# Two-cut Mamba and MoE kernel: B/C row load schedule for the first chunk, parity of the activation double buffer, and bank numbering of the tail's products

A Trainium2 kernel in raw Bass for eight cores, reviewed for correctness before it was run.

## The reference

~~~python
import numpy as np
import jax
import jax.numpy as jnp
def _softmax(x, axis=-1):
    return jax.nn.softmax(x, axis=axis)
def _gelu(x):
    return jax.nn.gelu(x, approximate=True)
def _silu(x):
    return jax.nn.silu(x)
def _sigmoid(x):
    return jax.nn.sigmoid(x)
def _layernorm(x, axis=-1, eps=1e-5):
    m = jnp.mean(x, axis=axis, keepdims=True)
    v = jnp.var(x, axis=axis, keepdims=True)
    return (x - m) / jnp.sqrt(v + eps)
def _scatter_add(tgt, idx, src, axis=0):
    return tgt.at[idx].add(src)
def _segment_sum(src, seg, n):
    return jax.ops.segment_sum(src, seg, n)
kernel_name = 'mk_seq_postln_d1_jaxref_1024_51e3da'
def setup_inputs(seed: int = 0):
    np.random.seed(seed)
    _w = jnp.asarray
    def _L0_attn_setup():
        import jax, jax.numpy as jnp
        import numpy as np
        from jax import lax
        BATCH, LENGTH, D_MODEL = (2, 2048, 1024)
        D_STATE, D_CONV, D_INNER = (16, 4, 2048)
        key = jax.random.key(seed)
        ks = jax.random.split(key, 9)
        s = 0.02
        return {'x': jax.random.normal(ks[0], (BATCH, LENGTH, D_MODEL), jnp.float32), 'W_in': jax.random.normal(ks[1], (D_MODEL, 2 * D_INNER), jnp.float32) * s, 'conv_w': jax.random.normal(ks[2], (D_INNER, 1, D_CONV), jnp.float32) * s, 'conv_b': jax.random.normal(ks[3], (D_INNER,), jnp.float32) * s, 'W_xproj': jax.random.normal(ks[4], (D_INNER, 2 * D_STATE), jnp.float32) * s, 'W_dt': jax.random.normal(ks[5], (D_INNER, D_INNER), jnp.float32) * s, 'b_dt': jax.random.normal(ks[6], (D_INNER,), jnp.float32) * s, 'A_log': jnp.log(jnp.arange(1, D_STATE + 1, dtype=jnp.float32)), 'D_param': jnp.ones((D_INNER,), jnp.float32), 'W_out': jax.random.normal(ks[7], (D_INNER, D_MODEL), jnp.float32) * s}
    _L0_attn_in = _L0_attn_setup()
    def _L0_ffn_setup():
        import jax, jax.numpy as jnp
        import numpy as np
        TOP_K = 2
        key = jax.random.key(seed)
        ks = jax.random.split(key, 8)
        B, S, D = (2, 2048, 1024)
        N_r, N_s = (16, 2)
        u = jax.random.normal(ks[0], (B, S, D), dtype=jnp.float32)
        centroids = jax.random.normal(ks[1], (N_r, D), dtype=jnp.float32)
        expert_biases = jnp.zeros((N_r,), dtype=jnp.float32)
        Wr = jax.random.normal(ks[2], (N_r, D, D), dtype=jnp.float32) * (1.0 / np.sqrt(D))
        br = jax.random.normal(ks[3], (N_r, D), dtype=jnp.float32) * 0.01
        Ws = jax.random.normal(ks[4], (N_s, D, D), dtype=jnp.float32) * (1.0 / np.sqrt(D))
        bs = jax.random.normal(ks[5], (N_s, D), dtype=jnp.float32) * 0.01
        return {'u': u, 'centroids': centroids, 'expert_biases': expert_biases, 'Wr': Wr, 'br': br, 'Ws': Ws, 'bs': bs}
    _L0_ffn_in = _L0_ffn_setup()
    _d = {
        "L0_attn_x": _L0_attn_in["x"],
        "L0_attn_W_in": _L0_attn_in["W_in"],
        "L0_attn_conv_w": _L0_attn_in["conv_w"],
        "L0_attn_conv_b": _L0_attn_in["conv_b"],
        "L0_attn_W_xproj": _L0_attn_in["W_xproj"],
        "L0_attn_W_dt": _L0_attn_in["W_dt"],
        "L0_attn_b_dt": _L0_attn_in["b_dt"],
        "L0_attn_A_log": _L0_attn_in["A_log"],
        "L0_attn_D_param": _L0_attn_in["D_param"],
        "L0_attn_W_out": _L0_attn_in["W_out"],
        "L0_ffn_centroids": _L0_ffn_in["centroids"],
        "L0_ffn_expert_biases": _L0_ffn_in["expert_biases"],
        "L0_ffn_Wr": _L0_ffn_in["Wr"],
        "L0_ffn_br": _L0_ffn_in["br"],
        "L0_ffn_Ws": _L0_ffn_in["Ws"],
        "L0_ffn_bs": _L0_ffn_in["bs"],
    }
    _x0 = _d["L0_attn_x"]
    _d["L0_attn_x"] = jax.random.normal(jax.random.fold_in(jax.random.key(seed), 1), (4, 4096, 1024), dtype=_x0.dtype)
    del _x0
    return _d
def reference(L0_attn_x, L0_attn_W_in, L0_attn_conv_w, L0_attn_conv_b, L0_attn_W_xproj, L0_attn_W_dt, L0_attn_b_dt, L0_attn_A_log, L0_attn_D_param, L0_attn_W_out, L0_ffn_centroids, L0_ffn_expert_biases, L0_ffn_Wr, L0_ffn_br, L0_ffn_Ws, L0_ffn_bs):
    def _L0_attn_ref(x, W_in, conv_w, conv_b, W_xproj, W_dt, b_dt, A_log, D_param, W_out):
        import jax, jax.numpy as jnp
        import numpy as np
        from jax import lax
        BATCH, LENGTH, D_MODEL = (2, 2048, 1024)
        D_STATE, D_CONV, D_INNER = (16, 4, 2048)
        B, L, _ = x.shape
        x_and_res = x @ W_in
        xi, res = jnp.split(x_and_res, 2, axis=-1)
        xc = lax.conv_general_dilated(xi.transpose(0, 2, 1), conv_w, window_strides=(1,), padding=[(D_CONV - 1, 0)], feature_group_count=D_INNER, dimension_numbers=('NCH', 'OIH', 'NCH')) + conv_b[None, :, None]
        xi = jax.nn.silu(xc.transpose(0, 2, 1))
        BC = xi @ W_xproj
        Bm, Cm = jnp.split(BC, 2, axis=-1)
        delta = jax.nn.softplus(xi @ W_dt + b_dt)
        A = -jnp.exp(A_log)
        def step(h, inp):
            u_i, d_i, B_i, C_i = inp
            dA = jnp.exp(d_i[:, None, :] * A[None, :, None])
            h = h * dA + d_i[:, None, :] * B_i[:, :, None] * u_i[:, None, :]
            y_i = jnp.sum(h * C_i[:, :, None], axis=1)
            return (h, y_i)
        h0 = jnp.zeros((B, D_STATE, D_INNER), xi.dtype)
        xs = (xi.transpose(1, 0, 2), delta.transpose(1, 0, 2), Bm.transpose(1, 0, 2), Cm.transpose(1, 0, 2))
        _, ys = lax.scan(step, h0, xs)
        y = ys.transpose(1, 0, 2) + xi * D_param
        y = y * jax.nn.silu(res)
        return y @ W_out
    def _L0_ffn_ref(u, centroids, expert_biases, Wr, br, Ws, bs):
        import jax, jax.numpy as jnp
        import numpy as np
        TOP_K = 2
        N_r = centroids.shape[0]
        N_s = Ws.shape[0]
        raw_scores = jnp.einsum('bsd,ed->bse', u, centroids)
        s = jax.nn.softmax(raw_scores + expert_biases, axis=-1)
        topk_vals, topk_idx = jax.lax.top_k(s, TOP_K)
        g_topk = jnp.sum(jax.nn.one_hot(topk_idx, N_r, dtype=s.dtype) * topk_vals[..., None], axis=-2)
        xe = jnp.einsum('bsd,eod->bseo', u, Wr) + br
        routed = jnp.einsum('bse,bseo->bso', g_topk, xe)
        shared = (jnp.einsum('bsd,eod->bso', u, Ws) + jnp.sum(bs, axis=0)) / N_s
        return u + routed + shared
    x = L0_attn_x
    x = _layernorm(x + _L0_attn_ref(x, L0_attn_W_in, L0_attn_conv_w, L0_attn_conv_b, L0_attn_W_xproj, L0_attn_W_dt, L0_attn_b_dt, L0_attn_A_log, L0_attn_D_param, L0_attn_W_out), axis=-1)
    x = _layernorm(x + _L0_ffn_ref(x, L0_ffn_centroids, L0_ffn_expert_biases, L0_ffn_Wr, L0_ffn_br, L0_ffn_Ws, L0_ffn_bs), axis=-1)
    return x
~~~

## The kernel before

This version deadlocked:

~~~text
DeadlockException: Deadlock detected!
simulate(): machine quiescent with 5 timeline(s) still parked — deadlock:
  core 0 I-10394: parked on SemWait { wait: SyncWait { sync_type: semaphore, id: 133, ant_name: Some("s_bcw"), wait_mode: sem_ge_imm, wait_value: Some(32), wait_reg: None }, receive_overhead_ns: 0 }
  core 0 I-16275: parked on SemWait { wait: SyncWait { sync_type: semaphore, id: 115, ant_name: Some("s_wdt0"), wait_mode: sem_ge_imm, wait_value: Some(32), wait_reg: None }, receive_overhead_ns: 12 }
  core 0 I-43620: parked on SemWait { wait: SyncWait { sync_type: semaphore, id: 125, ant_name: Some("s_mm"), wait_mode: sem_ge_imm, wait_value: Some(63), wait_reg: None }, receive_overhead_ns: 4 }
  core 0 I-443: parked on SemWait { wait: SyncWait { sync_type: semaphore, id: 167, ant_name: Some("s_ya"), wait_mode: sem_ge_imm, wait_value: Some(51), wait_reg: None }, receive_overhead_ns: 8 }
  core 0 I-66879: parked on SemWait { wait: SyncWait { sync_type: semaphore, id: 153, ant_name: Some("s_dA"), wait_mode: sem_ge_imm, wait_value: Some(57), wait_reg: None }, receive_overhead_ns: 11 }
  Core 0: SP waits for an instruction of its own.
  The program has branches, so an instruction said to be still to come may never run.
  Core 0: SP is stuck at I-10394 (EventSemaphore, just before kernel.py:583): s_bcw (Sem133) is 16 and must be >= 32. SP I-10406 (DMACopy, kernel.py:565) would add 16, but comes 12 instructions after this wait, on the same engine; 25 more instructions would add to it.
[cut]
~~~

Parts that the change does not touch are left out, as marked.

~~~python
import contextlib
import numpy as np
import concourse.bass as bass
import concourse.mybir as mybir
from concourse.bass_utils import run_bass_kernel_spmd
F32 = mybir.dt.float32
BF16 = mybir.dt.bfloat16
I32 = mybir.dt.uint32
ALU = mybir.AluOpType
AF = mybir.ActivationFunctionType
AX = mybir.AxisListType
D = 1024
C2 = 2048
NST = 16
TV = 4096
TA = 256
KALL = TV // TA
KCUT = 11
QC = 4
QW = QC * TA
NSTEP = 4 * NST
CT = C2 // 128
NEXP = 16
EPS = 1e-5
NFIX = 16
SW = 20
NPRE = 8
NXT = 8
NBAS = 14
NU2T = 12
SHLAG = 9
NX = 3
NCV = 2
NDT = 2
NB = 7
LAG = 3
LAGY = 2
NCOMB = 1
ND = 6
DEPTH = {"x": NX, "cv": NCV, "dt": NDT}
POOL_N = (1, 6, 11)
class Cut:
    def __init__(self, PK, NK, RB, QT):
        self.PK, self.NK, self.RB, self.QT = PK, NK, RB, QT
        self.NT = (NK - PK) * TA // 128
        self.NBLK = (2 * self.NT * 128 - NEXP) // RB + NEXP
        self.NTHR = self.NT * 128 // RB + 1
FIRST = Cut(0, KCUT, 384, 9)
SECOND = Cut(KCUT, KALL, 256, 20)
NTM = max(c.NT for c in (FIRST, SECOND))
NBM = max(c.NBLK for c in (FIRST, SECOND))
NKT = max(NEXP + c.NTHR + c.NBLK for c in (FIRST, SECOND))
XROWS = max(c.NBLK * c.RB for c in (FIRST, SECOND))
ZROWS = max(c.RB for c in (FIRST, SECOND))
# ... lines 55 to 62 left out
def build_nc():
# ... lines 64 to 66 left out
    dm = lambda n, s, t, k="ExternalInput": nc.dram_tensor(n, s, t, kind=k).ap()
# ... lines 68 to 103 left out
    sb = lambda n, s, t: es.enter_context(nc.sbuf_tensor(n, s, t))
# ... lines 105 to 113 left out
    PP = es.enter_context(nc.psum_tensor("PP", [128, 4096], F32))
    pb = [PP[:, i * 512:(i + 1) * 512] for i in range(8)]
    RA = sb("RA", [128, 16384], F32)
    esF = contextlib.ExitStack()
    sf = lambda n, s, t: esF.enter_context(nc.sbuf_tensor(n, s, t))
# ... lines 119 to 199 left out
    YB = PP[:, 2 * QW:3 * QW]
    quarter = lambda buf, qd: buf[:, qd * QW:(qd + 1) * QW]
    S = lambda n: es.enter_context(nc.semaphore(n))
# ... lines 203 to 284 left out
    s_sh = S("s_sh")
    s_b2 = S("s_b2")
    s_sc = S("s_sc")
    s_wl = [S(f"s_wl{i}") for i in range(3)]
# ... lines 289 to 304 left out
    wbf = {"x": wbx, "cv": wbc, "dt": wbd}
    def programs(cut):
        PK, NK, NT, RB, NBLK, NTHR = cut.PK, cut.NK, cut.NT, cut.RB, cut.NBLK, cut.NTHR
        NQ, NR0, NS = 4 * NK, PK * NSTEP, NK * NSTEP
        DOFF = (2 - 4 * (NK - 1)) % ND
        T0 = PK * TA
        JT = RB // 128
        NCLR = NBLK + NBLK - NFIX
        NSP = max(0, NT - NBAS)
        GROUPS = [range(t, min(t + 4, NT)) for t in range(0, NT, 4)]
        NG = len(GROUPS)
        LASTORDER = list(range(NSP, NT)) + list(range(NSP))
        def is_real(k):
            return k >= PK
        LATE = {4: 3, 5: 4, 6: 7, 7: 8, 8: 18, 9: 19, 10: 23, 11: 24, 12: 34, 13: 35, 14: 39, 15: 40}
        def shift(k):
            return 14 if k == 0 else 0
        def bc_step(k):
            if k + 1 >= PK:
                return 49 if k == 0 else 38
            return 30 + shift(k)
        def cast_steps(k):
            return (45, 47) if k == 0 else (22, 36)
        def dt_step(k, c):
            if k + 1 >= PK:
                return 50 + (11 * c) // 16 if k == 0 else 39 + (23 * c) // 16
            return 46 + c if k == 0 else 32 + (29 * c) // 16
        def stage_at(k, s):
            out = []
            if k == 0:
                out += [("dt", 0, c) for c in LATE if LATE[c] == s]
            if k + 1 < NK:
                f = s - shift(k)
                if f % 3 == 0 and 0 <= f < 24:
                    out.append(("xi", k + 1, f // 3))
                if f % 3 == 2 and 0 <= f < 26:
                    out.append(("cv", k + 1, f // 3))
                if s == bc_step(k):
                    out.append(("bc", k + 1, 0))
                for c in range(CT):
                    if s == dt_step(k, c) and not (k < 0 and c in LATE):
                        out.append(("dt", k + 1, c))
            if k >= 1 and is_real(k) and s % 3 == 1 and s < 24:
                out.append(("rs", k, s // 3))
            if k < 0 and is_real(0) and s >= 46 and s % 2 == 0 and s < 62:
                out.append(("rs", 0, (s - 46) // 2))
            return out
        def weight_of(key):
            kind, k, p = key
            if kind == "xi":
                return ("x", p)
            if kind == "rs":
                return ("x", 8 + p)
            if kind == "cv":
                return ("cv", p)
# ... lines 360 to 382 left out
        USE, SLOT, LAST, AT = number_stages()
# ... lines 384 to 406 left out
        def u_cast(e, k):
            if is_real(k):
                e.wait_ge(s_xibr, 4 * (k - PK + 1))
            else:
                e.wait_ge(s_xib, 4 * (k + 1))
        def product_done(e, r):
            if on_pool(r):
                e.wait_ge(s_yp, n_pool(r))
            else:
                e.wait_ge(s_ym, n_dve(r))
        def buffer_free(e, st):
# ... lines 418 to 424 left out
        def bank(key):
            return pb[6 + USE[key] % 2]
        def pool_front(ge):
            def load_x(k):
                if k >= 2:
                    key = ("rs", k - 2, 7) if is_real(k - 2) else ("xi", k - 2, 7)
                    ge.wait_ge(s_mm, USE[key] + 1)
                ge.dma_start(
# ... lines 433 to 435 left out
            def cast_weights(key):
                r, i = weight_of(key)
                j, dep = SLOT[key], DEPTH[weight_of(key)[0]]
                if j >= dep:
                    ge.wait_ge(s_mm, USE[LAST[(r, j - dep)]] + 1)
                    ge.wait_ge(s_wst[r][j % dep], 16 * (j // dep))
                ge.dma_start(out=wslot[r][j % dep], in_=wsrc[r][i]).then_inc(s_wc[r][j % dep], 16)
            def cast_u(k, half):
                if k >= 1:
                    ge.wait_ge(s_mm, USE[("dt", k - 1, CT - 1)] + 1)
                for qd in (2 * half, 2 * half + 1):
                    ge.wait_ge(s_u, 4 * k + qd + 1)
                    ge.tensor_copy(quarter(xib, qd), quarter(u_b[k % 2], qd)).then_inc(s_xibr, 1)
            def product(st):
                r, n = st - NR0, st % NST
                ge.wait_ge(s_scan, st + 1)
                ge.wait_ge(s_car, st + 1)
                ge.tensor_tensor(ct3(hb[st % NB][:]), ct3(hb[st % NB][:]),
                                 bcl[n][:, TA:2 * TA].rearrange("p (o t) -> p o t", o=1)
                                 .broadcast_to([128, QC, TA]), ALU.mult).then_inc(s_yp, 1)
            def prepare(q):
                k, qd = q // 4, q % 4
                ge.wait_ge(s_d, q + 1)
                ge.wait_ge(s_u, q + 1)
                if q >= 2:
                    ge.wait_ge(s_dbu, NST * (q - 1))
                    ge.wait_ge(s_hc, q - 1)
                ge.tensor_tensor(du[q % 2][:], d_of(q), quarter(u_b[k % 2], qd),
                                 ALU.mult).then_inc(s_du, 1)
                d0 = ct3(d_of(q))[:, :, 0:1].rearrange("p c o -> p o c")
                ge.tensor_tensor(nc4(zt[q % 2][:]), d0.broadcast_to([128, NST, QC]),
                                 negA[:].rearrange("p (n o) -> p n o", o=1).broadcast_to([128, NST, QC]),
                                 ALU.mult).then_inc(s_z, 1)
            def carry_in(q):
                k, qd = q // 4, q % 4
                ge.wait_ge(s_e, q + 1)
                if q >= 4:
                    ge.wait_ge(s_car, NST * (q - 3))
                ge.wait_ge(s_b0[k % 2], 16 * (k // 2 + 1))
                ge.wait_ge(s_du, q + 1)
                if q >= 1:
                    ge.wait_ge(s_hc, q)
                w = slice(qd * NST * QC, (qd + 1) * NST * QC)
                ge.tensor_tensor(zt[q % 2][:], zt[q % 2][:], carry[:, w], ALU.mult).then_inc(s_pb, 1)
                du0 = ct3(du[q % 2][:])[:, :, 0:1].rearrange("p c o -> p o c")
                ge.tensor_tensor(nc4(wt[:]), du0.broadcast_to([128, NST, QC]),
                                 b0t[k % 2][:].rearrange("p (n o) -> p n o", o=1)
                                 .broadcast_to([128, NST, QC]), ALU.mult).then_inc(s_pb, 1)
                ge.wait_ge(s_pb, 2 * (q + 1))
                if q >= 2:
                    ge.wait_ge(s_pad, NST * (q - 1))
                ge.tensor_tensor(hc[q % 2][:], zt[q % 2][:], wt[:], ALU.add).then_inc(s_hc, 1)
            def tail_weights(i):
                if i == 0:
# ... lines 490 to 492 left out
                if i == 3:
                    ge.wait_ge(s_ws, 16)
                    ge.dma_start(out=wst.rearrange("p (a c) -> (p a) c", c=D),
                                 in_=Wsx[1].rearrange("p (a c) -> (p a) c", c=D),
                                 accum_op=ALU.add, max_dma_last_dim=4096).then_inc(s_ws, 16)
                if i == 5:
                    ge.wait_ge(s_ws, 32)
# ... lines 500 to 521 left out
            for st in range(NS):
# ... lines 523 to 530 left out
                if PK > 0 and k == 3 and s % 8 == 4:
                    ge.dma_start(out=wbx[8 + s // 8], in_=W_inx[8 + s // 8]).then_inc(s_wres, 16)
                if PK <= k + 1 < NK and s in cast_steps(k):
                    cast_u(k + 1, cast_steps(k).index(s))
                if s == 40 and k + 2 < NK:
                    load_x(k + 2)
                ge.wait_ge(s_bc[n], 16 * (k + 1))
                ge.wait_ge(s_du, q + 1)
                buffer_free(ge, st)
                ge.tensor_tensor(ct3(hb[st % NB][:])[:, :, 1:TA], ct3(du[q % 2][:])[:, :, 1:TA],
                                 bcl[n][:, 1:TA].rearrange("p (o t) -> p o t", o=1)
                                 .broadcast_to([128, QC, TA - 1]), ALU.mult).then_inc(s_dbu, 1)
# ... lines 543 to 546 left out
                if q + 1 < NQ:
                    if n == (11 if k == 0 else 6):
                        prepare(q + 1)
                    if n == 15:
# ... lines 551 to 554 left out
        def sp_front(sy):
            sy.dma_start(out=colt[:], in_=cols).then_inc(s_const, 16)
            sy.dma_start(out=sid128[:], in_=id128f).then_inc(s_const, 16)
            sy.dma_start(out=cwt, in_=convw).then_inc(s_const, 16)
            sy.dma_start(out=ktab[:], in_=ktabh.broadcast_to([128, NKT])).then_inc(s_k1, 16)
            sy.dma_start(out=pcol[:], in_=pcolh).then_inc(s_k1, 16)
            sy.dma_start(out=ebt[:], in_=eb.rearrange("(o n) -> o n", o=1)
                         .broadcast_to([128, NEXP])).then_inc(s_k1, 16)
            def store_bc(k):
                sy.wait_ge(s_ev, USE[("bc", k, 0)] + 1)
                sy.dma_start(out=bc_hbm[k], in_=bcst[k % 2][:]).then_inc(s_bcw, 16)
                sy.dma_start(out=b0_hbm[k].rearrange("(n o) -> n o", o=1),
                             in_=bcst[k % 2][0:NST, 0:1]).then_inc(s_b0w, 16)
            def load_b0(k):
                sy.wait_ge(s_b0w, 16 * (k + 1))
                if k >= 2:
                    sy.wait_ge(s_hc, 4 * (k - 1))
                sy.dma_start(out=b0t[k % 2][:], in_=b0_hbm[k:k + 1, :].broadcast_to([128, NST])
                             ).then_inc(s_b0[k % 2], 16)
            def load_bc(k, n):
                sy.wait_ge(s_bcw, 16 * (k + 1))
                if k >= 1:
                    last = (k - 1) * NSTEP + 3 * NST + n
                    if last >= NR0:
                        product_done(sy, last - NR0)
                    else:
                        sy.wait_ge(s_dbu, last + 1)
                if is_real(k):
                    sy.dma_start(
                        out=bcl[n][:].rearrange("p (j t) -> p j t", t=TA),
                        in_=bc_hbm[k].rearrange("(j n) t -> n j t", n=NST)[n:n + 1]
                        .broadcast_to([128, 2, TA])).then_inc(s_bc[n], 16)
                else:
                    sy.dma_start(out=bcl[n][:, 0:TA],
                                 in_=bc_hbm[k][n:n + 1, :].broadcast_to([128, TA])
                                 ).then_inc(s_bc[n], 16)
            def store_g(q):
                r = q - 4 * PK
                sy.wait_ge(s_g, r + 1)
                sy.dma_start(out=quarter(g_sp[q // 4], q % 4), in_=g_b[r % 2][:]).then_inc(s_gst[r % 2], 16)
            def keep_weights(key):
                r, i = weight_of(key)
# ... lines 597 to 599 left out
            def load_weights(key):
                r, i = weight_of(key)
                j, dep = SLOT[key], DEPTH[weight_of(key)[0]]
                before = LAST[(r, j - dep)]
                sy.wait_ge(s_mm, USE[before] + 1)
                if before[1] == 0:
                    sy.wait_ge(s_wst[r][j % dep], 16 * (j // dep))
                if key[0] == "rs" and PK > 0:
# ... lines 608 to 636 left out
            def clear_rows(i):
                sy.wait_ge(s_zt, 48)
                if i < NBLK:
                    sy.dma_start(out=xs[i * RB:(i + 1) * RB, :], in_=zb16[0:RB, :]).then_inc(s_xz, 16)
                else:
                    b = NFIX + i - NBLK
                    sy.dma_start(out=ys[b * RB:(b + 1) * RB, :], in_=zb32[0:RB, :]).then_inc(s_xz, 16)
            for st in range(NS):
# ... lines 645 to 650 left out
                if k >= 2 and s % 8 == 5 and 8 * (k - 2) + s // 8 < NCLR:
                    clear_rows(8 * (k - 2) + s // 8)
                if k == NK - 1 and s == 40:
                    sy.wait_ge(s_mm, len(USE))
                    sy.wait_ge(s_ev, len(USE))
# ... lines 656 to 660 left out
                    sy.wait_ge(s_du, NQ - 4)
                    sy.wait_ge(s_g, 4 * (NK - PK - 1))
                    for t in range(NPRE):
                        sy.dma_start(out=bas(t), in_=xN[T0 + t * 128:T0 + (t + 1) * 128, :]
                                     ).then_inc(s_xt[t % NXT], 16)
                        if t == 0:
                            load_g(sy, 0)
                            load_g(sy, 1)
                for key in issue.get((k, s), []):
                    load_weights(key)
                if k + 1 < NK:
                    if s == bc_step(k) + 2:
                        store_bc(k + 1)
                    if s == bc_step(k) + 4:
                        load_b0(k + 1)
                    if s >= 49:
                        load_bc(k + 1, s - 49)
                if s == 0 and k >= 1:
                    load_bc(k, NST - 1)
                if n == 2 and q - 1 >= 4 * PK:
                    store_g(q - 1)
            store_g(NQ - 1)
        def pe_front(te):
            def run(key):
                kind, k, p = key
                i = USE[key]
                if i >= 2:
                    te.wait_ge(s_ev, i - 1)
                b = bank(key)
                if kind in ("xi", "rs"):
                    j = SLOT[key]
                    te.wait_ge(s_x[k % 2], 16 * (k // 2 + 1))
# ... lines 693 to 699 left out
                    mm.then_inc(s_mm, 1)
                if kind == "cv":
                    j = SLOT[key]
                    te.wait_ge(s_ev, USE[("xi", k, p)] + 1)
# ... lines 704 to 711 left out
                    mm.then_inc(s_mm, 1)
                if kind == "bc":
                    te.wait_ge(s_wxp, 16)
                    u_cast(te, k)
# ... lines 716 to 747 left out
            mm.then_inc(s_bits, 1)
            for k in range(-1, NK):
                for s in range(NSTEP):
                    for key in stage_at(k, s):
# ... lines 752 to 755 left out
        def act_front(se):
# ... lines 757 to 760 left out
            def evac(key):
                kind, k, p = key
                i = USE[key]
                b = bank(key)
                se.wait_ge(s_mm, i + 1)
                if kind == "xi":
                    if k >= 1:
                        se.wait_ge(s_mm, USE[("cv", k - 1, p)] + 1)
                        se.wait_ge(s_halo, k + 1)
                    se.activation(out=xr3[:, 2 * p:2 * p + 2, 3:3 + TA], in_=ct3(b),
                                  func=AF.Copy).then_inc(s_ev, 1)
                if kind == "cv":
                    if k >= 2:
                        se.wait_ge(s_du, 4 * (k - 1))
                        u_cast(se, k - 2)
                        if is_real(k - 2):
                            se.wait_ge(s_yd, 4 * (k - 2 - PK + 1))
                    for c in range(2):
                        ct = 2 * p + c
                        ins = se.activation(out=u_b[k % 2][:, ct * TA:(ct + 1) * TA],
                                            in_=b[:, c * TA:(c + 1) * TA],
                                            func=AF.Identity, bias=cvb_c[:, ct:ct + 1])
                    ins.then_inc(s_ev, 1)
                if kind == "bc":
                    if k >= 2:
                        se.wait_ge(s_bcw, 16 * (k - 1))
                        se.wait_ge(s_b0w, 16 * (k - 1))
                    se.activation(out=bcst[k % 2][:], in_=b[0:32, 0:TA], func=AF.Copy).then_inc(s_ev, 1)
                if kind == "dt":
                    q = 4 * k + p // 4
                    if q >= ND:
                        se.wait_ge(s_du, q - ND + 1)
                        se.wait_ge(s_z, q - ND + 1)
                        se.wait_ge(s_dA, (q - ND + 1) * NST)
                    se.activation(out=d_of(q)[:, p % 4 * TA:(p % 4 + 1) * TA], in_=b[:, 0:TA],
                                  func=AF.Exp, bias=bdt_c[:, p:p + 1]).then_inc(s_ev, 1)
                if kind == "rs":
                    if k > PK:
                        se.wait_ge(s_g, 4 * (k - 1 - PK) + p // 2 + 1)
                    se.activation(out=sres[:, p * 512:(p + 1) * 512], in_=b,
                                  func=AF.Copy).then_inc(s_ev, 1)
            def silu_u(k, half):
                se.wait_ge(s_ev, USE[("cv", k, 4 * half + 3)] + 1)
                for qd in (2 * half, 2 * half + 1):
                    se.activation(out=quarter(u_b[k % 2], qd), in_=quarter(u_b[k % 2], qd),
                                  func=AF.Silu).then_inc(s_u, 1)
                if not is_real(k):
                    if k >= 1:
                        se.wait_ge(s_mm, USE[("dt", k - 1, CT - 1)] + 1)
                    for qd in (2 * half, 2 * half + 1):
                        se.wait_ge(s_u, 4 * k + qd + 1)
                        se.activation(out=quarter(xib, qd), in_=quarter(u_b[k % 2], qd),
                                      func=AF.Copy).then_inc(s_xib, 1)
                if half == 1 and k + 1 < NK:
                    se.wait_ge(s_mm, USE[("cv", k, 7)] + 1)
                    se.activation(out=xr3[:, :, 0:3], in_=xr3[:, :, TA:TA + 3],
                                  func=AF.Copy).then_inc(s_halo, 1)
            def silu_res(k, qd):
                se.wait_ge(s_ev, USE[("rs", k, 2 * qd + 1)] + 1)
                se.activation(out=quarter(sres, qd), in_=quarter(sres, qd), func=AF.Silu).then_inc(s_sr, 1)
            def softplus(k, qd):
                se.wait_ge(s_ev, USE[("dt", k, 4 * qd + 3)] + 1)
                se.activation(out=d_of(4 * k + qd), in_=d_of(4 * k + qd), func=AF.Ln,
                              bias=1.0).then_inc(s_d, 1)
            def first_decay(q):
                se.wait_ge(s_z, q + 1)
                se.activation(out=zt[q % 2][:], in_=zt[q % 2][:], func=AF.Exp).then_inc(s_e, 1)
            def decay(st):
# ... lines 829 to 832 left out
                if st >= NR0 + 2:
                    if on_pool(st - 2 - NR0):
                        se.wait_ge(s_scan, st - 1)
                    else:
                        se.wait_ge(s_ym, n_dve(st - 2 - NR0))
                        se.wait_ge(s_car, st - 1)
# ... lines 839 to 845 left out
                se.activation(out=ct3(dec[b])[:, :, 1:TA],
                              in_=ct3(d_of(q))[:, :, 1:TA],
                              func=AF.Exp, scale=negA[:, n:n + 1]).then_inc(s_dA, 1)
            def keep_carry(st):
# ... lines 850 to 854 left out
                if st >= NSTEP:
                    se.wait_ge(s_hc, st // NST + 1)
                src = dec[decay_slot(st)] if in_psum else hb[st % NB][:]
                se.activation(out=carry[:, s * QC:(s + 1) * QC].rearrange("p (c o) -> p c o", o=1),
                              in_=ct3(src)[:, :, TA - 1:TA], func=AF.Copy).then_inc(s_car, 1)
# ... lines 860 to 865 left out
                              func=AF.Copy).then_inc(s_pad, 1)
            def seed_y(q):
                k, qd, r = q // 4, q % 4, q - 4 * PK
                if r == 0 and NR0 == 0:
                    se.wait_ge(s_bits, 1)
                elif r == 0:
                    se.wait_ge(s_scan, max(t for t in range(NR0) if decay_slot(t) == 2) + 1)
                else:
                    se.wait_ge(s_g, r)
                for c in range(QC):
                    ct = qd * QC + c
                    ins = se.activation(out=YB[:, c * TA:(c + 1) * TA],
                                        in_=u_b[k % 2][:, ct * TA:(ct + 1) * TA],
                                        func=AF.Copy, scale=Dp_c[:, ct:ct + 1])
                ins.then_inc(s_yd, 1)
            def softplus_at(k, s):
                for qd in range(4):
                    if k == 0 and qd >= 1 and s == LATE[4 * qd + 3] + 1:
                        softplus(0, qd)
                    if k + 1 < NK and s == dt_step(k, 4 * qd + 3) + 1 and not (k < 0 and qd >= 1):
                        softplus(k + 1, qd)
            def dense(k, s):
                if s > 0:
                    for key in stage_at(k, s - 1):
                        evac(key)
                softplus_at(k, s)
                if k + 1 < NK:
                    for half in range(2):
                        if s == (13 if half == 0 and k + 1 >= PK else 26) + shift(k):
                            silu_u(k + 1, half)
                if k == -1 and is_real(0) and s == NSTEP - 1:
                    for qd in range(4):
                        silu_res(0, qd)
                if k >= 1 and is_real(k):
                    for half in range(2):
# ... lines 901 to 927 left out
        def dve_front(ve):
# ... lines 929 to 951 left out
            def combine(q):
# ... lines 953 to 957 left out
                if r == 0:
                    ve.wait_ge(s_zt, 48)
                ve.tensor_tensor(g_b[r % 2][:], YB, quarter(sres, qd), ALU.mult).then_inc(s_g, 1)
            for st in range(NS):
                k, q, n = st // NSTEP, st // NST, st % NST
# ... lines 963 to 969 left out
                ve.tensor_tensor_scan(out=hout, data0=dec[b], data1=hb[st % NB][:], initial=0.0,
                                      op0=ALU.mult, op1=ALU.add).then_inc(s_scan, 1)
                if r >= NST and n == NCOMB:
                    combine(q - 1)
# ... lines 974 to 979 left out
        def front_done(e):
            for i in range(2):
                e.wait_ge(s_gst[i], 16 * 2 * (NK - PK))
            e.wait_ge(s_car, NS)
            e.wait_ge(s_yp, n_pool(NS - NR0 - 1))
            e.wait_ge(s_ya, NS - NR0)
            e.wait_ge(s_g, 4 * (NK - PK))
            e.wait_ge(s_mm, len(USE))
            e.wait_ge(s_ev, len(USE))
# ... lines 989 to 1030 left out
        def sp_tail(sy):
# ... lines 1032 to 1034 left out
            def load_tile(t):
                if t >= NXT:
                    sy.wait_ge(s_r, t - NXT + 1)
                if t >= NBAS:
                    sy.wait_ge(s_bst[(t - NBAS) % 4], 16 * ((t - NBAS) // 4 + 1))
                sy.dma_start(out=bas(t), in_=xN[T0 + t * 128:T0 + (t + 1) * 128, :]
                             ).then_inc(s_xt[t % NXT], 16)
            def store_base(t):
                sy.wait_ge(s_b2, t + 1)
                if t >= 4:
                    sy.wait_ge(s_bst[t % 4], 16 * (t // 4))
                sy.dma_start(out=base_hbm[t * 128:(t + 1) * 128, :], in_=bas(t)).then_inc(s_bst[t % 4], 16)
            for t in range(NT):
                if t == 2:
# ... lines 1049 to 1096 left out
            sy.sem_inc(s_moe, 1)
            for i, t in enumerate(LASTORDER):
                sy.wait_ge(s_out, i + 1)
                sy.dma_start(out=o[t * 128:(t + 1) * 128, :], in_=yg[i % 4][1]).then_inc(s_os[i % 4], 16)
                if NBAS <= t < NBAS + NSP:
                    b = t - NBAS
                    sy.wait_ge(s_bst[b % 4], 16 * (len(range(b % 4, NSP, 4)) + b // 4))
                    sy.dma_start(out=bas(b), in_=base_hbm[b * 128:(b + 1) * 128, :]).then_inc(s_bst[b % 4], 16)
            for i in range(4):
                sy.wait_ge(s_os[i], 16 * len(range(i, NT, 4)))
        def pe_tail(te):
            te.wait_ge(s_wol, 16)
            uses = [0]
            evac = []
            def banks():
                if uses[0] >= 2:
                    kind, t = evac[uses[0] - 2]
                    te.wait_ge(s_r if kind == "o" else s_b2, t + 1)
                uses[0] += 1
                return 2 * ((uses[0] - 1) % 2)
            def out_proj(t):
                te.wait_ge(s_gl[(t // 2) % 2], 16 * (t // 4 + 1))
                b = banks()
                evac.append(("o", t))
                for k in range(CT):
                    for h in range(2):
                        mm = te.matmul(pb[b + h],
                                       gt[(t // 2) % 2][:, k * TA + (t % 2) * 128:k * TA + (t % 2) * 128 + 128],
                                       wout[:, k * D + h * 512:k * D + (h + 1) * 512],
                                       start=(k == 0), stop=(k == CT - 1))
                mm.then_inc(s_op, 1)
            def transp(t):
                te.wait_ge(s_cast, t + 1)
                if t >= 2:
                    te.wait_ge(s_tpe, t - 1)
                for k in range(8):
# ... lines 1133 to 1157 left out
                        te.matmul(out, ones[:], msum[:, (g - 1) * NEXP:g * NEXP], start=False, stop=True)
                gtr = rb[g % 2][:, 128:384].bitcast(BF16)
                for j in range(size):
                    mm = te.transpose(gtr[0:NEXP, j * 128:(j + 1) * 128],
                                      gat[:, (4 * g + j) * NEXP:(4 * g + j + 1) * NEXP], ident[:])
                mm.then_inc(s_rk, 1)
            def shared(t):
                te.wait_ge(s_wmh, 1)
                te.wait_ge(s_wbr, 16)
                te.wait_ge(s_bsw, 48)
                te.wait_ge(s_tpe, t + 1)
                te.wait_ge(s_rkc, 2 * (t // 4 + 1))
                b = banks()
                evac.append(("s", t))
                for h in range(2):
                    for k in range(8):
                        te.matmul(pb[b + h], u2T(t, k),
                                  wm[:, k * D + h * 512:k * D + (h + 1) * 512], start=(k == 0), stop=False)
                    mm = te.matmul(pb[b + h], gT[:, t * 128:(t + 1) * 128],
                                   wbr[:, h * 512:(h + 1) * 512], start=False, stop=True)
                mm.then_inc(s_sh, 1)
            te.wait_ge(s_k0, 32)
            te.wait_ge(s_idn, 2)
            for t in range(NT):
                out_proj(t)
                if t >= 1:
# ... lines 1184 to 1186 left out
                for g in range(NG):
                    if t == GROUPS[g][-1] + 4:
                        ranks(g)
                if t >= SHLAG:
                    shared(t - SHLAG)
            transp(NT - 1)
            scores(NT - 2)
            scores(NT - 1)
            for g in range(NG - 1):
                if GROUPS[g][-1] + 4 >= NT:
                    ranks(g)
            shared(NT - SHLAG)
            shared(NT - SHLAG + 1)
            ranks(NG - 1)
            te.wait_ge(s_msum, NG)
            te.wait_ge(s_rkc, 2 * (NG - 1))
            te.matmul(rb[NG % 2][:, 0:NEXP], ones[:], msum[:, (NG - 1) * NEXP:NG * NEXP],
                      start=True, stop=True).then_inc(s_cnt, 1)
            for t in range(NT - SHLAG + 2, NT):
                shared(t)
            def xtrans(i):
# ... lines 1208 to 1215 left out
            def expert(i):
# ... lines 1217 to 1219 left out
                if i < 2:
                    te.wait_ge(s_b2, NT - 1 + i)
                else:
                    te.wait_ge(s_ye, i - 1)
# ... lines 1224 to 1244 left out
        def act_tail(se):
# ... lines 1246 to 1267 left out
            for t in range(NT):
# ... lines 1269 to 1272 left out
                if t == 9:
                    se.wait_ge(s_bsw, 48)
                se.activation(out=u2b[:, t * D:(t + 1) * D], in_=bas(t), func=AF.Copy).then_inc(s_cast, 1)
                for g in range(NG):
                    if t == GROUPS[g][-1] + 2:
# ... lines 1278 to 1322 left out
        def dve_tail(ve):
# ... lines 1324 to 1334 left out
            def normalise(x, out, c, n):
                col = lambda i: st[:, c + i:c + i + 1]
                ve.wait_ge(s_ag, n + 1)
                cs.done(ve.tensor_scalar(col(17), col(13), EPS, None, ALU.add))
                ve.wait_ge(s_rs, n + 1)
                cs.wait()
                cs.done(ve.scalar_tensor_tensor(out=col(18), in0=col(16), scalar=col(16), in1=col(17),
                                                op0=ALU.mult, op1=ALU.mult))
                cs.wait()
                cs.done(ve.tensor_scalar(col(18), col(18), -0.5, 1.5, ALU.mult, ALU.add))
                cs.wait()
                cs.done(ve.tensor_tensor(col(19), col(18), col(16), ALU.mult))
                cs.wait()
                return ve.tensor_scalar(out, x, col(12), col(19), ALU.subtract, ALU.mult)
            def first_norm(t):
                ve.wait_ge(s_op, t + 1)
                ve.wait_ge(s_xt[t % NXT], 16 * (t // NXT + 1))
                ve.tensor_tensor(bas(t), banks(), bas(t), ALU.add).then_inc(s_r, 1)
                ve.wait_ge(s_r, t + 1)
                moments(bas(t), t * SW)
                normalise(bas(t), bas(t), t * SW, t).then_inc(s_u2, 1)
            uses = [0]
            def banks():
                uses[0] += 1
                return pp2[(uses[0] - 1) % 2]
            def add_shared(t):
                ve.wait_ge(s_sh, t + 1)
                ve.wait_ge(s_cast, t + 1)
                ve.scalar_tensor_tensor(out=bas(t), in0=bas(t), scalar=2.0, in1=banks(),
                                        op0=ALU.mult, op1=ALU.add).then_inc(s_b2, 1)
            def split_bias():
                ve.wait_ge(s_k2, 16)
                ve.tensor_copy(bsp[0], bsf[0]).then_inc(s_bsp, 1)
                ve.wait_ge(s_bsp, 1)
                ve.tensor_tensor(bsf[1], bsf[0], bsp[0], ALU.subtract).then_inc(s_bsp, 1)
                ve.wait_ge(s_bsp, 2)
                ve.tensor_copy(bsp[1], bsf[1]).then_inc(s_bsp, 1)
                ve.wait_ge(s_bsp, 3)
                ve.tensor_tensor(bsf[0], bsf[1], bsp[1], ALU.subtract).then_inc(s_bsp, 1)
                ve.wait_ge(s_bsp, 4)
                ve.tensor_copy(bsp[2], bsf[0]).then_inc(s_bsp, 1)
            e3 = lambda ap: ap.rearrange("p (j e) -> p j e", e=NEXP)
            desc = ktab[:, 0:NEXP]
            def router(g):
# ... lines 1379 to 1388 left out
                cs.done(ve.tensor_tensor(e3(sc), e3(rb[g % 2][:, 0:w]),
                                         ebt[:].rearrange("p (o e) -> p o e", o=1)
                                         .broadcast_to([128, size, NEXP]), ALU.add))
                cs.wait()
                cs.done(ve.reduce_max(m1, e3(sc), axis=AX.X))
# ... lines 1394 to 1416 left out
                cs.wait()
                ve.tensor_tensor(msk[:, gs], o1, o2, ALU.add).then_inc(s_pick, 1)
                ve.wait_ge(s_ex, 2 * (g + 1))
                g1, g2 = gts[0][:, 4 * g:4 * g + size], gts[1][:, 4 * g:4 * g + size]
# ... lines 1421 to 1428 left out
                cs.wait()
                ve.tensor_tensor(gat[:, gs], t1, sc, ALU.add).then_inc(s_pick, 1)
                ve.wait_ge(s_pick, 2 * g + 1)
                sumj = msk[:, gs].rearrange("p (j e) -> p e j", e=NEXP)
# ... lines 1433 to 1436 left out
                else:
                    ve.wait_ge(s_msum, g)
                    ve.tensor_tensor(msum[:, g * NEXP:(g + 1) * NEXP], msum[:, (g - 1) * NEXP:g * NEXP],
                                     ms4[g][:], ALU.add).then_inc(s_msum, 1)
            def take_ranks(g):
                ve.wait_ge(s_rk, g + 1)
# ... lines 1443 to 1520 left out
            def evac_y(i):
# ... lines 1522 to 1524 left out
                else:
                    ve.wait_ge(s_sc, 16 * 2 * NT)
                ve.tensor_copy(yo[i % 3], pp2[i % 2]).then_inc(s_ye, 1)
            for i in range(JT * NFIX):
                evac_y(i)
# ... lines 1530 to 1629 left out
def kernel(L0_attn_x, L0_attn_W_in, L0_attn_conv_w, L0_attn_conv_b,
# ... lines 1631 to 1634 left out
    B = x.shape[0]
# ... lines 1636 to 1682 left out
~~~

## The change

The first cut computes its B/C projection late in chunk 0, so its broadcast loads are moved behind the store that feeds them and then catch up two or three per step. The `u_b` double buffer is indexed by `(k + NK) % 2`, so that the last chunk always uses the same half whatever the number of chunks. The tail's PSUM bank pair is derived on TensorE and VectorE from one list, `PRODUCTS`, in place of two separate counters.

~~~diff
--- before.py
+++ after.py
@@ -313,8 +313,12 @@
         NSP = max(0, NT - NBAS)
         GROUPS = [range(t, min(t + 4, NT)) for t in range(0, NT, 4)]
         NG = len(GROUPS)
         LASTORDER = list(range(NSP, NT)) + list(range(NSP))
+        PRODUCTS = []
+        for t in range(NT):
+            PRODUCTS += [("o", t), ("s", t - SHLAG)] if t >= SHLAG else [("o", t)]
+        PRODUCTS += [("s", t) for t in range(NT - SHLAG, NT)]
         def is_real(k):
             return k >= PK
         LATE = {4: 3, 5: 4, 6: 7, 7: 8, 8: 18, 9: 19, 10: 23, 11: 24, 12: 34, 13: 35, 14: 39, 15: 40}
         def shift(k):
@@ -444,9 +448,9 @@
                 if k >= 1:
                     ge.wait_ge(s_mm, USE[("dt", k - 1, CT - 1)] + 1)
                 for qd in (2 * half, 2 * half + 1):
                     ge.wait_ge(s_u, 4 * k + qd + 1)
-                    ge.tensor_copy(quarter(xib, qd), quarter(u_b[k % 2], qd)).then_inc(s_xibr, 1)
+                    ge.tensor_copy(quarter(xib, qd), quarter(u_b[(k + NK) % 2], qd)).then_inc(s_xibr, 1)
             def product(st):
                 r, n = st - NR0, st % NST
                 ge.wait_ge(s_scan, st + 1)
                 ge.wait_ge(s_car, st + 1)
@@ -459,9 +463,9 @@
                 ge.wait_ge(s_u, q + 1)
                 if q >= 2:
                     ge.wait_ge(s_dbu, NST * (q - 1))
                     ge.wait_ge(s_hc, q - 1)
-                ge.tensor_tensor(du[q % 2][:], d_of(q), quarter(u_b[k % 2], qd),
+                ge.tensor_tensor(du[q % 2][:], d_of(q), quarter(u_b[(k + NK) % 2], qd),
                                  ALU.mult).then_inc(s_du, 1)
                 d0 = ct3(d_of(q))[:, :, 0:1].rearrange("p c o -> p o c")
                 ge.tensor_tensor(nc4(zt[q % 2][:]), d0.broadcast_to([128, NST, QC]),
                                  negA[:].rearrange("p (n o) -> p n o", o=1).broadcast_to([128, NST, QC]),
@@ -564,8 +568,13 @@
                 sy.wait_ge(s_ev, USE[("bc", k, 0)] + 1)
                 sy.dma_start(out=bc_hbm[k], in_=bcst[k % 2][:]).then_inc(s_bcw, 16)
                 sy.dma_start(out=b0_hbm[k].rearrange("(n o) -> n o", o=1),
                              in_=bcst[k % 2][0:NST, 0:1]).then_inc(s_b0w, 16)
+            def bc_loads(k, s):
+                if bc_step(k) == 49:
+                    late = {54: (0, 1, 2), 55: (3, 4, 5), 56: (6, 7)}
+                    return late.get(s, (s - 49,) if s > 56 else ())
+                return (s - 49,) if s >= 49 else ()
             def load_b0(k):
                 sy.wait_ge(s_b0w, 16 * (k + 1))
                 if k >= 2:
                     sy.wait_ge(s_hc, 4 * (k - 1))
@@ -672,10 +681,10 @@
                     if s == bc_step(k) + 2:
                         store_bc(k + 1)
                     if s == bc_step(k) + 4:
                         load_b0(k + 1)
-                    if s >= 49:
-                        load_bc(k + 1, s - 49)
+                    for n1 in bc_loads(k, s):
+                        load_bc(k + 1, n1)
                 if s == 0 and k >= 1:
                     load_bc(k, NST - 1)
                 if n == 2 and q - 1 >= 4 * PK:
                     store_g(q - 1)
@@ -776,9 +785,9 @@
                         if is_real(k - 2):
                             se.wait_ge(s_yd, 4 * (k - 2 - PK + 1))
                     for c in range(2):
                         ct = 2 * p + c
-                        ins = se.activation(out=u_b[k % 2][:, ct * TA:(ct + 1) * TA],
+                        ins = se.activation(out=u_b[(k + NK) % 2][:, ct * TA:(ct + 1) * TA],
                                             in_=b[:, c * TA:(c + 1) * TA],
                                             func=AF.Identity, bias=cvb_c[:, ct:ct + 1])
                     ins.then_inc(s_ev, 1)
                 if kind == "bc":
@@ -801,16 +810,16 @@
                                   func=AF.Copy).then_inc(s_ev, 1)
             def silu_u(k, half):
                 se.wait_ge(s_ev, USE[("cv", k, 4 * half + 3)] + 1)
                 for qd in (2 * half, 2 * half + 1):
-                    se.activation(out=quarter(u_b[k % 2], qd), in_=quarter(u_b[k % 2], qd),
+                    se.activation(out=quarter(u_b[(k + NK) % 2], qd), in_=quarter(u_b[(k + NK) % 2], qd),
                                   func=AF.Silu).then_inc(s_u, 1)
                 if not is_real(k):
                     if k >= 1:
                         se.wait_ge(s_mm, USE[("dt", k - 1, CT - 1)] + 1)
                     for qd in (2 * half, 2 * half + 1):
                         se.wait_ge(s_u, 4 * k + qd + 1)
-                        se.activation(out=quarter(xib, qd), in_=quarter(u_b[k % 2], qd),
+                        se.activation(out=quarter(xib, qd), in_=quarter(u_b[(k + NK) % 2], qd),
                                       func=AF.Copy).then_inc(s_xib, 1)
                 if half == 1 and k + 1 < NK:
                     se.wait_ge(s_mm, USE[("cv", k, 7)] + 1)
                     se.activation(out=xr3[:, :, 0:3], in_=xr3[:, :, TA:TA + 3],
@@ -874,9 +883,9 @@
                     se.wait_ge(s_g, r)
                 for c in range(QC):
                     ct = qd * QC + c
                     ins = se.activation(out=YB[:, c * TA:(c + 1) * TA],
-                                        in_=u_b[k % 2][:, ct * TA:(ct + 1) * TA],
+                                        in_=u_b[(k + NK) % 2][:, ct * TA:(ct + 1) * TA],
                                         func=AF.Copy, scale=Dp_c[:, ct:ct + 1])
                 ins.then_inc(s_yd, 1)
             def softplus_at(k, s):
                 for qd in range(4):
@@ -1105,20 +1114,17 @@
             for i in range(4):
                 sy.wait_ge(s_os[i], 16 * len(range(i, NT, 4)))
         def pe_tail(te):
             te.wait_ge(s_wol, 16)
-            uses = [0]
-            evac = []
-            def banks():
-                if uses[0] >= 2:
-                    kind, t = evac[uses[0] - 2]
-                    te.wait_ge(s_r if kind == "o" else s_b2, t + 1)
-                uses[0] += 1
-                return 2 * ((uses[0] - 1) % 2)
+            def banks(kind, t):
+                i = PRODUCTS.index((kind, t))
+                if i >= 2:
+                    before, tb4 = PRODUCTS[i - 2]
+                    te.wait_ge(s_r if before == "o" else s_b2, tb4 + 1)
+                return 2 * (i % 2)
             def out_proj(t):
                 te.wait_ge(s_gl[(t // 2) % 2], 16 * (t // 4 + 1))
-                b = banks()
-                evac.append(("o", t))
+                b = banks("o", t)
                 for k in range(CT):
                     for h in range(2):
                         mm = te.matmul(pb[b + h],
                                        gt[(t // 2) % 2][:, k * TA + (t % 2) * 128:k * TA + (t % 2) * 128 + 128],
@@ -1166,10 +1172,9 @@
                 te.wait_ge(s_wbr, 16)
                 te.wait_ge(s_bsw, 48)
                 te.wait_ge(s_tpe, t + 1)
                 te.wait_ge(s_rkc, 2 * (t // 4 + 1))
-                b = banks()
-                evac.append(("s", t))
+                b = banks("s", t)
                 for h in range(2):
                     for k in range(8):
                         te.matmul(pb[b + h], u2T(t, k),
                                   wm[:, k * D + h * 512:k * D + (h + 1) * 512], start=(k == 0), stop=False)
@@ -1348,20 +1353,18 @@
                 return ve.tensor_scalar(out, x, col(12), col(19), ALU.subtract, ALU.mult)
             def first_norm(t):
                 ve.wait_ge(s_op, t + 1)
                 ve.wait_ge(s_xt[t % NXT], 16 * (t // NXT + 1))
-                ve.tensor_tensor(bas(t), banks(), bas(t), ALU.add).then_inc(s_r, 1)
+                ve.tensor_tensor(bas(t), banks("o", t), bas(t), ALU.add).then_inc(s_r, 1)
                 ve.wait_ge(s_r, t + 1)
                 moments(bas(t), t * SW)
                 normalise(bas(t), bas(t), t * SW, t).then_inc(s_u2, 1)
-            uses = [0]
-            def banks():
-                uses[0] += 1
-                return pp2[(uses[0] - 1) % 2]
+            def banks(kind, t):
+                return pp2[PRODUCTS.index((kind, t)) % 2]
             def add_shared(t):
                 ve.wait_ge(s_sh, t + 1)
                 ve.wait_ge(s_cast, t + 1)
-                ve.scalar_tensor_tensor(out=bas(t), in0=bas(t), scalar=2.0, in1=banks(),
+                ve.scalar_tensor_tensor(out=bas(t), in0=bas(t), scalar=2.0, in1=banks("s", t),
                                         op0=ALU.mult, op1=ALU.add).then_inc(s_b2, 1)
             def split_bias():
                 ve.wait_ge(s_k2, 16)
                 ve.tensor_copy(bsp[0], bsf[0]).then_inc(s_bsp, 1)
~~~

## The check

The check is the build for the chip, then a run in the instruction-level simulator with its race detector on. The run must end, and the outputs must be finite and agree with the reference within bounds. The ways it can end:

A. it passes
B. a data race: two accesses to the same memory (SBUF, PSUM or DRAM) that nothing orders, a PSUM bank conflict among them
C. a semaphore race: a wait that different increments can meet, or an increment or clear that is not ordered with a wait and can change what the wait sees
D. deadlock or hang: instructions wait on each other for ever, whether the build finds the cycle, the simulator stops, or the run times out
E. NaN or inf turns up in an output or on the way
F. wrong values: finite, but they differ from the reference by more than the check allows
G. a read of memory that was never written or still holds another tile's data, or an access out of bounds
H. the build refuses the kernel: no space, an operand or instruction that the hardware rules do not allow, or a check of the builder such as low-precision accumulation
I. the chip stops the program with an error

## The review, before the run

**The old deadlock.** In the first cut `PK = 0`, so `bc_step(0)` is 49. `store_bc(1)` sits at step 51, but `load_bc(1, 0)` sat at step 49 and waited for `s_bcw >= 32`. `bc_loads` now gives nothing at 49 to 53, then (0,1,2), (3,4,5), (6,7) at 54 to 56. Steps 57 to 63 give 8 to 14, and row 15 still comes at `s == 0` of the next chunk. That is 16 rows, each once, all after the store at 51 and `load_b0` at 53. In the second cut `bc_step(0)` is 44, so its store is at 46 and loads from 49 are safe. Later chunks with `bc_step` 38 store at 40.

**New waits of SP in that window.** `load_bc(1, n)` waits for the product of step 48 + n. The latest products needed are 50 at step 54, 53 at step 55 and 55 at step 56. The old rule would have needed 53, 54 and 55, so no wait is stricter.

The risk is that SP holds back a dt weight that TensorE needs before that product can finish. The old report shows ScalarE in the evacuation of dt(1,4), with `s_dA` at 56. Decays therefore run about three steps ahead of `dense`. Product 55 then needs the stages of step 52, which use the third dt weight. That weight's slot frees after step 50, so it can be issued before SP reaches 56. The same count closes steps 57 to 63: product 62 needs at most the stage of step 59, whose weight slot frees at 57. The `issue` table is not shown, so this part is inferred.

**Overwrite of `bcl[n]`.** The product is the last reader of the row, and `product_done` precedes the DMA. `s_bcw` and `s_b0w` each have one outstanding store at a time. Safe.

**`u_b` parity.** With `NK = 11` the last chunk moves from half 0 to half 1; with 16 nothing changes. Cast, `prepare`, cv evacuation, the SiLU, the `xib` copy and `seed_y` all changed together. Consecutive chunks still alternate. Reuse is guarded at distance two by `s_du`, `u_cast` and `s_yd`. This matches `DOFF`, which already pins the last chunk's `d` slots, and suits the early `load_g` loads at `k == NK - 1, s == 40`. Those wait for `s_du >= NQ - 4` and `s_g`, which cover chunk `NK - 2` only.

One doubt remains. Chunk 0 of the first cut now writes half 1 during the prologue, and any unseen setup buffer aliased there would race. `cwt` is such an unseen slice.

**Tail banks.** TensorE issues `o(t)` then `s(t - 9)` and finally the remaining `s`, exactly the order of `PRODUCTS` for NT = 22 and NT = 10. Its waits on item i − 2 are the same as before. VectorE now picks the bank by the same index, so its call order no longer changes the bank. The total is 2·NT items. The last two are `s(NT-2)` on pair 0 and `s(NT-1)` on pair 1, which fits `te.wait_ge(s_b2, NT - 1 + i)` in `expert`. A cycle would need VectorE to reach `first_norm(t + 2)` before `add_shared(t - 9)`; that loop is not visible.

**PSUM.** Each product half is 512 fp32, one bank. The Trainium skill's PSUM page (PSUM — Partial Sum Buffer) says two engines on one bank and quadrant collide. `s_op`/`s_sh` one way and `s_r`/`s_b2` the other keep them apart.

**Counts.** `s_gst` gets 2 stores per chunk and semaphore, matching `front_done`. Row clearing needs 44 slots in the first cut, with 72 available. Fourteen `bas` slots with 8 spilled tiles balance in `LASTORDER`.

**Numerics and build.** No arithmetic, dtype or shape changes. No visible call of `banks()` without arguments remains.

**Least trusted.** The first cut beyond chunk 0, which the earlier run never reached: the aliased regions around the early tail loads, and the hidden VectorE tail order.

A 0.52, B 0.17, C 0.03, D 0.12, E 0.02, F 0.08, G 0.03, H 0.02, I 0.01

Forecast: A

## The result

The version passed the check. It also gave the right result on a Trainium2 chip.

## Why

**The B/C loads of chunk 1, first cut.** The earlier run decides this place. With `PK = 0`, `bc_step(0)` is 49, so `store_bc(1)` stands at step 51. The old line `if s >= 49:` put `load_bc(1, 0)` at step 49.

In SP's code order the waiter came first and the store after it. The load waited on `sy.wait_ge(s_bcw, 16 * (k + 1))`, which is 32. Only chunk 0's store had counted, and the report reads "s_bcw (Sem133) is 16 and must be >= 32", with the next increment "12 instructions after this wait, on the same engine". SP waited for itself, and four other timelines were parked with it.

Now `bc_loads` returns nothing for steps 49 to 53 in this case. The store at 51 therefore precedes every load of chunk 1 in SP's program.

The counts hold. Rows 0 to 7 go out at steps 54 to 56, rows 8 to 14 at steps 57 to 63, and row 15 from `if s == 0 and k >= 1:`. That is 16 rows, each once, so Pool's `ge.wait_ge(s_bc[n], 16 * (k + 1))` can be met for every `n`. A row left out of `late` would leave that wait at 16 of 32 (not run).

Only this case takes the new table. With `PK = 11`, `bc_step(0)` is 44 and the store is at 46. Later chunks that use 38 store at 40. All of these lie before step 49.

**Overwriting a row still in use.** `product_done(sy, last - NR0)` still guards each moved DMA into `bcl[n]`. For chunk 1 it waits for product 48 + n, the last use of that row by chunk 0. Moving loads later cannot weaken this guard. Whether SP, held in that wait, could keep a dt weight from TensorE depends on the order of weight loads. The pass shows that no such cycle closed, but not how much room was left.

**The half of `u_b`.** All printed writers and readers moved to `u_b[(k + NK) % 2]`: `cast_u`, `prepare`, the cv evacuation, both activations of `silu_u` that touch `u_b`, and `seed_y`. Consecutive chunks still alternate, so the guards at distance two stay correct: `se.wait_ge(s_du, 4 * (k - 1))`, `u_cast(se, k - 2)` and the `s_yd` wait.

For `NK = 16` the index is unchanged. For `NK = 11` it flips, and chunk 10 moves from half 0 to half 1. One reader left at `k % 2` would have read the other chunk's half in the first cut only (not run).

**The tail's PSUM pairs.** TensorE's visible order is `out_proj(t)`, then `shared(t - SHLAG)` from t = 9 on, then the remaining `shared`. `PRODUCTS` lists the same order, 44 items for NT = 22 and 20 for NT = 10. TensorE's own bank choice and waits are thus the same as the old counter gave.

On VectorE the pair now follows the item, through `return pp2[PRODUCTS.index((kind, t)) % 2]`, and not the order of calls. Reuse is ordered by `te.wait_ge(s_r if before == "o" else s_b2, tb4 + 1)`. The last two items are `("s", NT-2)` on pair 0 and `("s", NT-1)` on pair 1, in both cuts. That agrees with `te.wait_ge(s_b2, NT - 1 + i)` in `expert`.

**What the evidence does not settle.** On core 0 the earlier run stopped in chunk 0 of the first cut. The report says nothing about the old `u_b` index or the old VectorE counter. Neither part was run without the other.

## On a chip

The version also gave the right result on a Trainium2 chip, so the pass carried over here. The Trainium skill's page "PSUM — Partial Sum Buffer" states that two engines in one bank and quadrant at once raise an error and can return wrong data. How many chip runs were made, and how close the orderings come to failing, rests on nothing shown.

## The review in hindsight

The forecast was right. The deciding step was "That is 16 rows, each once, all after the store at 51 and `load_b0` at 53": it places waiter and store in SP's order and counts the increments. The two checks against TensorE's printed order in the tail and against `expert` were also sound, as was the list of moved `u_b` uses.

One argument was weaker than it looked: "The old rule would have needed 53, 54 and 55, so no wait is stricter." The comparison is right, but in the old run SP stopped before it reached those product waits, so being no stricter does not show that they can be met. The work was done by the next paragraph, from weight slots, which the review itself marked as inferred.

"Product 55 then needs the stages of step 52" also went further than the report allows. The report has a wait for `s_dA` at 57, which fits VectorE's scan, and an `s_mm` wait at 63, which suggests decay 55 had run before that stage was evacuated. In VectorE's order of scans and products the wait for `s_dA` at 57 is that of scan 56 and stands after product 55, so the step is refuted.

## What to carry to other kernels

When a producer's step in a hand-written schedule can move, check on the engine that issues the producer that each of that engine's own waits on its semaphore stands after the increments which the waited value needs, for each special case of the schedule and not only the common one. After moving the loads, count that each index is still issued exactly once. When the parity of a double buffer changes, list every writer and reader and try one odd and one even chunk count, since a missed use can show in only one of them. Where two engines number the same banks, deriving the number from the item makes the choice independent of each engine's call order, but waits that count those items can still depend on that order.
